# A change to a kernel

A Trainium2 kernel in raw Bass. Each change is traced through the code before it is run; then its result is given, and at the end why.

## The inputs

From the reference program:

~~~python
kernel_name = 'mk_decoder_postln_d1_seqx_r2_85cf12'
~~~

The reference program's inputs, by name, type and shape:

~~~text
x: float32 [8, 512, 512]
ctx_1024: float32 [8, 512, 512]
L0_attn_w_attn: float32 [1024, 512]
L0_attn_b_attn: float32 [1024]
L0_attn_w_k2: float32 [512, 512]
L0_attn_b_k2: float32 [512]
L0_attn_w_proj: float32 [512, 512]
L0_attn_b_proj: float32 [512]
L0_xattn_Wv: float32 [32, 32]
L0_xattn_Wk: float32 [32, 32]
L0_xattn_Wq: float32 [32, 32]
L0_xattn_Wo: float32 [512, 512]
L0_xattn_bo: float32 [512]
L0_ffn_gate_w: float32 [512, 8]
L0_ffn_w0: float32 [512, 512]
L0_ffn_b0: float32 [512]
L0_ffn_w1: float32 [512, 512]
L0_ffn_b1: float32 [512]
~~~

## The kernel

This version passes the check below. Parts that the changes do not touch are left out, as marked.

~~~python
from contextlib import ExitStack
import numpy as np
import concourse.bass as bass
from concourse import mybir
F32 = mybir.dt.float32
F32R = mybir.dt.float32r
BF16 = mybir.dt.bfloat16
ALU = mybir.AluOpType
ACT = mybir.ActivationFunctionType
AX = mybir.AxisListType.X
BATCH, SEQ, DIM, HEADS, EXPERTS = 8, 512, 512, 16, 8
P = 128
HEAD_DIM = DIM // HEADS
TILES = SEQ // P
GROUPS = DIM // P
PER = P // HEAD_DIM
NG = BATCH * GROUPS
STEPS = GROUPS * TILES
SCALE_SELF = float(HEAD_DIM) ** -0.5
SCALE_CROSS = float(DIM) ** -0.5
LEAK = 0.02
EPS = 1e-5
NEG = -1.0e30
LEAD = 5
PAUSE = 400
LAG = 2
class Flag:
    def __init__(self, sem):
        self.sem, self.count = sem, 0
class Program:
    ENGINES = ("tensor", "vector", "scalar", "gpsimd", "sync")
    def __init__(self, nc, ctx):
        self.nc, self.ctx = nc, ctx
        self.queue = {e: [] for e in self.ENGINES}
        self.waited = {e: {} for e in self.ENGINES}
    def flag(self, name):
        return Flag(self.ctx.enter_context(self.nc.semaphore(name)))
    def put(self, engine, build, waits=(), flag=None, by=1):
        seen, need = self.waited[engine], {}
        for w in waits:
            if w is not None and seen.get(w[0], 0) < w[1]:
                need[w[0]] = max(need.get(w[0], 0), w[1])
        seen.update(need)
        self.queue[engine].append((list(need.items()), build, flag, by))
        if flag is None:
            return None
        flag.count += by
        return (flag, flag.count)
    def emit(self, engine, eng):
        for need, build, flag, by in self.queue[engine]:
            for f, value in need:
                eng.wait_ge(f.sem, value)
            ins = build(eng)
            if flag is not None:
                ins.then_inc(flag.sem, by)
def build(nc, t):
    sems = ExitStack()
    with sems:
        prog = Program(nc, sems)
        shared = Shared(nc, sems, prog)
        for phase in (self_softmax_phase, self_memory_phase, cross_phase):
            with ExitStack() as ctx:
                phase(nc, ctx, prog, shared, t)
        prog.put("sync", lambda e: e.nop(), waits=shared.stores)
        with nc.Block() as block:
            for engine in Program.ENGINES:
                bind(block, prog, engine)
def bind(block, prog, engine):
    def body(eng):
        prog.emit(engine, eng)
    {"tensor": block.tensor, "vector": block.vector, "scalar": block.scalar,
     "gpsimd": block.gpsimd, "sync": block.sync}[engine](body)
class Shared:
    def __init__(self, nc, ctx, prog):
        def sb(name, shape, dt=F32):
            return ctx.enter_context(nc.sbuf_tensor(name, shape, dt))
        self.bank = [ctx.enter_context(nc.psum_tensor(f"bank{i}", [P, 512], F32)) for i in range(8)]
# ... lines 78 to 86 left out
        self.pe = {n: prog.flag(f"pe_{n}") for n in names}
        self.dve = {n: prog.flag(f"dve_{n}") for n in ("max", "split", "norm", "ln", "misc", "ffn")}
        self.act = {n: prog.flag(f"act_{n}") for n in ("exp", "evac", "misc", "ln")}
        self.pool = {n: prog.flag(f"pool_{n}") for n in ("mask", "const", "add")}
        const = self.pool["const"]
# ... lines 92 to 102 left out
def weave(*tasks):
    live = [[gen, 0.0, float(total)] for gen, total in tasks if gen is not None]
    while live:
        task = min(live, key=lambda x: x[1] / x[2])
        try:
            task[1] += next(task[0])
        except StopIteration:
            live.remove(task)
def chain(*gens):
    for gen in gens:
        yield from gen
class Background:
    def __init__(self, *gens):
        self.gen, self.ahead = chain(*gens), 0.0
    def share(self, ns):
        self.ahead -= ns
        while self.ahead < 0:
            cost = next(self.gen, None)
            if cost is None:
                return
            self.ahead += cost
            yield cost
    def rest(self):
        return self.gen
def run(gen):
    for _ in gen:
        pass
def on_pool(sh, build, waits, flag):
    sh.pool_last = sh.prog.put("gpsimd", build, waits=[*waits, sh.pool_last], flag=flag)
    return sh.pool_last
def split(prog, engine_hi, hi, lo, x, waits, flag, act_flag=None):
    if engine_hi == "scalar":
        got = prog.put("scalar", lambda e: e.activation(hi, x, ACT.Copy), waits=waits, flag=act_flag)
    else:
        got = prog.put("vector", lambda e: e.tensor_copy(hi, x), waits=waits, flag=flag)
    return prog.put("vector", lambda e: e.tensor_tensor(lo, x, hi.bitcast(F32), ALU.subtract),
                    waits=[*waits, got], flag=flag)
class Banks:
    def __init__(self, *numbers):
        self.idle = list(numbers)
    def turn(self):
        self.idle.append(self.idle.pop(0))
        return self.idle[-1]
    def hold(self):
        return self.idle.pop(0)
    def release(self, bank):
        self.idle.append(bank)
BANDS = (slice(0, 3, 2), slice(1, 3, 1), slice(0, 4, 3))
class Stacks:
    def __init__(self, nc, ctx, prog, name, operands, ring):
        self.prog, self.ring = prog, ring
        self.tile = [ctx.enter_context(nc.sbuf_tensor(f"{name}{r}", [P, operands, PER, SEQ], F32R))
                     for r in range(ring)]
        self.landed = [[prog.flag(f"{name}_landed{r}_{j}") for j in range(PER)] for r in range(ring)]
        self.shift_landed = [prog.flag(f"{name}_shift_landed{r}") for r in range(ring)]
        self.ready = {}
        self.read = [None] * ring
    def flags(self):
        return [*(f for slot in self.landed for f in slot), *self.shift_landed]
# ... lines 162 to 174 left out
def softmax_attention(sh, prog, stacks, group, kt, causal, scale, ptiles, p_free, p_ready):
    slot = group % stacks.ring
    first = kt * P if causal else 0
    q0 = min(first, SEQ - 256)
    ptile = ptiles[(group * TILES + kt) % (LAG + 1)]
    for j in range(PER):
# ... lines 181 to 184 left out
        done = prog.put("tensor", lambda e, bank=bank, j=j: e.matmul(
            bank[:, 0:SEQ - q0], kq[0:98, 1, j, kt * P:kt * P + P], kq[0:98, 0, j, q0:SEQ],
            start=True, stop=True),
            waits=[stacks.ready[(group, j)], sh.shift_ready[group], sh.bank_read[b]], flag=sh.pe["scores_t"])
        if kt == TILES - 1 and j == PER - 1:
            stacks.read[slot] = done
        got = prog.put("scalar", lambda e, bank=bank, j=j: e.activation(
# ... lines 192 to 204 left out
def add_weights(sh, group, kt, causal, ptiles, ready):
    added, new = sh.added, ptiles[(group * TILES + kt) % (LAG + 1)]
    first = kt * P if causal else 0
    out = added[:, :, first:SEQ]
    old, waits = out, [ready]
# ... lines 210 to 217 left out
def weighted_sum(sh, prog, ptile, ready, v, v_ready, kt, causal, out_bank, flag):
    first = kt * P if causal else 0
    for j in range(PER):
        rows = slice(HEAD_DIM * j, HEAD_DIM * j + HEAD_DIM)
        got = prog.put("tensor", lambda e, j=j, rows=rows: e.matmul(
            sh.bank[out_bank][rows, first:SEQ], v(j), ptile[:, j, 0:SEQ - first],
            start=(kt == 0), stop=(kt == TILES - 1), skip_group_check=True),
            waits=[ready, v_ready, sh.bank_read[out_bank] if kt == 0 else None], flag=flag)
    return got
def head_max(sh, prog, stacks, group, j, causal):
    slot, m = group % stacks.ring, sh.negmax[group % 2]
    kq = stacks.tile[slot]
    for qt in range(TILES):
        b = sh.sm_next
        sh.sm_next ^= 1
        bank = sh.bank[b]
        keys = P * (qt + 1) if causal else SEQ
        done = prog.put("tensor", lambda e, bank=bank, qt=qt, keys=keys: e.matmul(
            bank[:, 0:max(keys, 256)], kq[0:96, 0, j, qt * P:qt * P + P], kq[0:96, 1, j, 0:max(keys, 256)],
# ... lines 237 to 247 left out
        sh.bank_read[b] = got
        yield max(keys, 256) / 2.4 + (60 if causal else 0)
    sh.maxed[group] = got
def shift_rows(sh, prog, stacks, group, maxed, bank):
# ... lines 252 to 269 left out
def evacuate(sh, prog, tile, bank, ready):
    sh.bank_read[bank] = prog.put("scalar", lambda e: e.activation(tile[:, :], sh.bank[bank][:, :], ACT.Copy),
                                  waits=[ready, sh.norm["last"]], flag=sh.act["misc"])
    return sh.bank_read[bank]
def total_sums(sh, prog, group, bank):
    added = sh.added
    for j in range(PER):
        rows = slice(HEAD_DIM * j, HEAD_DIM * j + HEAD_DIM)
        sh.added_read = prog.put("tensor", lambda e, j=j, rows=rows: e.matmul(
            sh.bank[bank][rows, :], sh.ones[:, :], added[:, j, :], start=True, stop=True, skip_group_check=True),
            waits=[sh.add_done[(group, TILES - 1)], sh.copied, sh.const, sh.bank_read[bank]], flag=sh.pe["pv"])
    sh.total_ready[group] = evacuate(sh, prog, sh.norm["total"], bank, sh.added_read)
def normalise(sh, prog, norm, dense, out, ready, out_free):
    raw, total, inverse = norm["raw"], norm["total"], norm["inverse"]
    def transposed(bank, wait):
        for k in range(TILES):
            done = prog.put("tensor", lambda e, k=k: e.transpose(
                sh.bank[bank][:, k * P:k * P + P], total[:, k * P:k * P + P], sh.ident[:, :]),
                waits=[wait, sh.bank_read[bank]], flag=sh.pe["small_t"])
        return done
    bank = dense.turn()
    done = transposed(bank, ready[1])
    inv = prog.put("vector", lambda e: e.reciprocal(
        inverse[:, :], sh.bank[bank][:, :].rearrange("p (a r) -> p a r", r=HEAD_DIM)[:, :, 0]),
        waits=[done, norm["last"]], flag=sh.dve["norm"])
    sh.bank_read[bank] = inv
    wide = prog.put("vector", lambda e: e.tensor_copy(
        total[:, :].rearrange("p (a r) -> p a r", r=HEAD_DIM),
        inverse[:, :].unsqueeze(2).to_broadcast([P, TILES * PER, HEAD_DIM])), waits=[inv, done], flag=sh.dve["norm"])
    yield TILES * 53
    bank2 = dense.turn()
    done = transposed(bank2, wide)
    norm["last"] = sh.bank_read[bank2] = prog.put("vector", lambda e: e.tensor_tensor(
        out, sh.bank[bank2][:, :], raw[:, :], ALU.mult),
        waits=[done, ready[0], out_free], flag=sh.dve["norm"])
    yield TILES * 53
def open_softmax(nc, ctx, prog, sh, stacks, name):
    sb = lambda n, shape: ctx.enter_context(nc.sbuf_tensor(f"{name}_{n}", shape, F32))
    sh.negmax = [sb(f"negmax{i}", [P, PER * TILES]) for i in range(2)]
    sh.shift = [sb(f"shift{i}", [PER * TILES, 2, P]) for i in range(2)]
    sh.added, sh.added_read, sh.add_done, sh.total_ready = sb("added", [P, PER, SEQ]), None, {}, {}
    sh.copied = None
    sh.negmax_read, sh.shift_free, sh.shift_ready = [None] * 2, [None] * 2, {}
    sh.sm_next = sh.st_next = 0
    sh.norm = {"raw": sb("y_raw", [P, SEQ]), "total": sb("row_sum", [P, SEQ]),
               "inverse": sb("inverse", [P, TILES * PER]), "last": None}
    sh.maxed = {}
    for r in range(stacks.ring):
        got = on_pool(sh, lambda e, r=r: e.memset(stacks.tile[r][96:128, 1, :, :].bitcast(F32), 1.0),
                      sh.wall, sh.pool["const"])
    return got
class LayerNorm:
    def __init__(self, nc, ctx, sh, prog, name):
        sb = lambda n, s: ctx.enter_context(nc.sbuf_tensor(f"{name}_{n}", s, F32))
        self.sh, self.prog = sh, prog
        self.stats, self.mv = sb("stats", [P, TILES, 6]), sb("mv", [P, TILES, 2])
        self.rstd, self.shift, self.power = sb("rstd", [P, TILES]), sb("shift", [P, TILES]), sb("power", [P, TILES])
        self.power_ready = on_pool(sh, lambda e: e.memset(self.power[:, :], -0.5), sh.wall, sh.pool["const"])
        self.applied = None
    def statistics(self, k, r, ready):
        put, flag = self.prog.put, self.sh.dve["ln"]
        g = put("vector", lambda e: e.bn_stats(self.stats[:, k, :], r), waits=[ready, self.applied, *self.sh.wall],
                flag=flag)
        self.last = put("vector", lambda e: e.bn_aggr(self.mv[:, k, :], self.stats[:, k, :]), waits=[g], flag=flag)
    def scales(self):
        put, flag = self.prog.put, self.sh.dve["ln"]
        g = put("vector", lambda e: e.tensor_scalar(self.rstd[:, :], self.mv[:, :, 1], EPS, None, ALU.add),
                waits=[self.last], flag=flag)
        g = on_pool(self.sh, lambda e: e.tensor_tensor(self.rstd[:, :], self.rstd[:, :], self.power[:, :], ALU.pow),
                    [g], self.sh.pool["mask"])
        self.ready = put("vector", lambda e: e.scalar_tensor_tensor(
            out=self.shift[:, :], in0=self.mv[:, :, 0], scalar=-1.0, in1=self.rstd[:, :],
            op0=ALU.mult, op1=ALU.mult), waits=[g], flag=flag)
    def apply(self, k, out, r, waits=()):
        self.applied = self.prog.put("scalar", lambda e: e.activation(
            out, r, ACT.Identity, bias=self.shift[:, k:k + 1], scale=self.rstd[:, k:k + 1]),
            waits=[self.ready, *waits], flag=self.sh.act["ln"])
        return self.applied
def matmul3(prog, out, pairs, waits, flag, start=True, stop=True):
    passes = [(a[x], b[y]) for a, b in pairs for x, y in ((0, 0), (1, 0), (0, 1))]
    for i, (a, b) in enumerate(passes):
        got = prog.put("tensor", lambda e, a=a, b=b, i=i: e.matmul(
            out, a, b, start=start and i == 0, stop=stop and i == len(passes) - 1),
            waits=waits, flag=flag if i == len(passes) - 1 else None)
        if i % 3 == 2 and i < len(passes) - 1:
            yield 3 * SEQ / 2.4
    return got
def load_split_weights(prog, sh, raw, raw_flags, jobs, free):
    got = {}
    for i, (key, hi, lo, src) in enumerate(jobs):
        r = i % len(raw)
        n = hi.shape[-1]
        tile = raw[r][:, 0:n]
        landed = prog.put("sync", lambda e, tile=tile, src=src: e.dma_start(tile, src),
                          waits=[free[r], *sh.wall], flag=raw_flags[r], by=16)
        got[key] = split(prog, "vector", hi, lo, tile, [landed, *sh.wall], sh.dve["split"])
        free[r] = got[key]
    return got, free
def self_softmax_phase(nc, ctx, prog, sh, t):
    sb = lambda name, shape, dt=F32: ctx.enter_context(nc.sbuf_tensor(name, shape, dt))
    put = prog.put
    Q, K, K2 = range(3)
    w_hi, w_lo = sb("w_hi", [P, GROUPS, 3 * DIM], F32R), sb("w_lo", [P, GROUPS, 3 * DIM], F32R)
    bias = sb("bias", [P, 3 * GROUPS])
    xt_hi = [sb(f"xt_hi{i}", [P, GROUPS, SEQ], F32R) for i in range(2)]
    xt_lo = [sb(f"xt_lo{i}", [P, GROUPS, SEQ], F32R) for i in range(2)]
    raw = [sb(f"raw{i}", [P, SEQ]) for i in range(GROUPS)]
    raw_landed = [prog.flag(f"raw_landed{i}") for i in range(GROUPS)]
    stage = [sb(f"stage{i}", [P, 4, SEQ]) for i in range(2)]
    memory = sb("memory", [P, 4, SEQ])
    stacks = Stacks(nc, ctx, prog, "qk", 2, 3)
    pt = [sb(f"pt{i}", [P, PER, SEQ]) for i in range(LAG + 1)]
    v = [sb(f"v{i}", [P, TILES, P]) for i in range(2)]
    v_landed = [prog.flag(f"v_landed{i}") for i in range(2)]
    y_ar = [sb(f"y_ar{i}", [P, SEQ]) for i in range(2)]
    y_stored = [prog.flag(f"y_stored{i}") for i in range(2)]
    memory_stored = prog.flag("memory_stored")
    bias_landed = prog.flag("bqk_landed")
    ones_ready = open_softmax(nc, ctx, prog, sh, stacks, "self")
    Y, dense = 4, Banks(5, 6, 7)
    put("sync", lambda e: e.dma_start(bias[:, 0:2 * GROUPS], t["b_attn"]), flag=bias_landed, by=16)
    landed = put("sync", lambda e: e.dma_start(bias[:, 2 * GROUPS:], t["b_k2"]), flag=bias_landed, by=16)
    kscale = 0.5 * LEAK * SCALE_SELF
    bias_ready = put("vector", lambda e: e.tensor_scalar(bias[:, 2 * GROUPS:], bias[:, 2 * GROUPS:], kscale, None,
                                                         ALU.mult), waits=[landed], flag=sh.dve["misc"])
    jobs = [((w, c), w_hi[:, c, w * DIM:(w + 1) * DIM], w_lo[:, c, w * DIM:(w + 1) * DIM],
             t["w_k2_t"][c * P:c * P + P, :] if w == K2 else t["w_attn_t"][c * P:c * P + P, w * DIM:(w + 1) * DIM])
            for w in (Q, K, K2) for c in range(GROUPS)]
    xt_ready, xt_landed, xt_free = {}, {}, [None, None]
    def fetch_xt(b, c):
        xt_landed[c] = put("sync", lambda e: e.dma_start(raw[c][:, :], t["x_t"][b, c * P:c * P + P, :]),
                           waits=[raw_free[c]], flag=raw_landed[c], by=16)
    def split_xt(b, c):
        xt_ready[b] = split(prog, "vector", xt_hi[b % 2][:, c, :], xt_lo[b % 2][:, c, :], raw[c][:, :],
                            [xt_landed[c], xt_free[b % 2]], sh.dve["split"])
        raw_free[c] = xt_ready[b]
# ... lines 406 to 411 left out
    def project(g, which):
# ... lines 413 to 415 left out
        pairs = [((w_hi[:, c, col:col + P], w_lo[:, c, col:col + P]),
                  (xt_hi[b % 2][:, c, :], xt_lo[b % 2][:, c, :])) for c in range(GROUPS)]
        done = yield from matmul3(prog, sh.bank[bank][:, :], pairs,
                                  [w_ready[(which, GROUPS - 1)], xt_ready[b], sh.bank_read[bank]], sh.pe["dense"])
        if which == K2 and h == GROUPS - 1:
            xt_free[b % 2] = done
        column = bias[:, which * GROUPS + h:which * GROUPS + h + 1]
        q_hi, q_lo, k_hi, k_lo = (memory[:, i, :] for i in range(4))
        if which == K2:
# ... lines 425 to 427 left out
            dense.release(bank)
            yield PAUSE
            hi = put("vector", lambda e: e.tensor_scalar(k_hi.bitcast(F32R), k_lo, 1.0, None, ALU.add),
                     waits=[th], flag=sh.dve["split"])
# ... lines 432 to 442 left out
        dense.release(bank)
        yield PAUSE
        if which == Q:
            got = put("vector", lambda e: e.scalar_tensor_tensor(
# ... lines 447 to 454 left out
    def load_v(g):
        b, h = divmod(g, GROUPS)
        src = t["x"][b].rearrange("(k p) d -> p k d", p=P)[:, :, h * P:h * P + P]
        v_ready[g] = put("sync", lambda e: e.dma_start(v[g % 2][:, :, :], src), waits=[v_free[g % 2]],
                         flag=v_landed[g % 2], by=16)
# ... lines 460 to 462 left out
    def sums(g, kt):
        u = (g * TILES + kt) % (LAG + 1)
        rows = weighted_sum(sh, prog, pt[u], p_ready[(g, kt)],
                            lambda j: v[g % 2][:, kt, HEAD_DIM * j:HEAD_DIM * j + HEAD_DIM],
                            v_ready[g], kt, True, Y, sh.pe["pv"])
        p_free[u] = (rows, sh.add_done[(g, max(kt, 1))], sh.copied)
        if kt == TILES - 1:
            v_free[g % 2] = rows
            y_raw_ready[g] = evacuate(sh, prog, sh.norm["raw"], Y, rows)
        yield 4 * (SEQ - kt * P) / 2.4
    def outputs(g):
        b, h = divmod(g, GROUPS)
        yield from normalise(sh, prog, sh.norm, dense, y_ar[g % 2][:, :], (y_raw_ready[g], sh.total_ready[g]), y_free[g % 2])
        y_free[g % 2] = put("sync", lambda e: e.dma_start(t["y_ar"][b, h * P:h * P + P, :], y_ar[g % 2][:, :]),
                            waits=[sh.norm["last"]], flag=y_stored[g % 2], by=16)
    def maxima(g, j):
        yield from head_max(sh, prog, stacks, g, j, True)
        if j == PER - 1:
            yield PAUSE
            shift_rows(sh, prog, stacks, g, sh.maxed[g], dense.turn())
            yield 53
    put("tensor", lambda e: e.nop(), waits=[ones_ready])
    projections = Background(*(project(g, which) for g in range(NG) for which in (Q, K, K2)))
    quarter = 3 * (3 * GROUPS * SEQ / 2.4 + PAUSE) / TILES
    run(projections.share(10 * quarter))
    load_v(0)
    load_v(1)
# ... lines 490 to 492 left out
    for g in range(NG):
        for kt in range(TILES):
            u = (g * TILES + kt) % (LAG + 1)
            ahead = g * TILES + kt + LEAD
            b, step = g // GROUPS, g % GROUPS * TILES + kt
            if b + 1 < BATCH:
                if step < GROUPS:
                    fetch_xt(b + 1, step)
                if 2 <= step < 2 + GROUPS:
                    split_xt(b + 1, step - 2)
            if kt == LAG and 1 <= g and g + 1 < NG:
                load_v(g + 1)
            weave(
                (softmax_attention(sh, prog, stacks, g, kt, True, SCALE_SELF, pt, p_free[u], p_ready), 700),
                (sums(*pending.pop(0)) if len(pending) == LAG else None, 900),
                (normal.share(225) if kt >= 2 and g > 0 else None, 225),
                (maxima(*divmod(ahead, PER)) if ahead < NG * PER else None, 900),
                (projections.share(quarter), quarter),
            )
            if kt == 0 and g > 0:
                total_sums(sh, prog, g - 1, dense.turn())
                normal = Background(outputs(g - 1))
            pending.append((g, kt))
    for job in pending:
        run(sums(*job))
    total_sums(sh, prog, NG - 1, dense.turn())
    run(outputs(NG - 1))
    tail = [*y_free, memory_free[0]]
    sh.wall = [(f, f.count) for f in (*sh.pe.values(), *sh.dve.values(), *sh.act.values(), *sh.pool.values(),
                                      *stacks.flags(), *raw_landed, *v_landed) if f.count] + tail
def self_memory_phase(nc, ctx, prog, sh, t):
    sb = lambda name, shape, dt=F32: ctx.enter_context(nc.sbuf_tensor(name, shape, dt))
# ... lines 525 to 527 left out
    RING = 3
# ... lines 529 to 535 left out
    xr = sb("mxr", [P, TILES, DIM])
    xr_ready = [None]
    ln = LayerNorm(nc, ctx, sh, prog, "ln1")
    small = prog.flag("m_small_landed")
    y_landed = [prog.flag(f"m_y_landed{i}") for i in range(3)]
# ... lines 541 to 550 left out
    def load_stack(g):
        b, h = divmod(g, GROUPS)
        r = g % RING
        src = t["memory"][b, h].rearrange("(j p) o q -> p o j q", p=HEAD_DIM)
        for band, operands in enumerate(BANDS):
            rows = slice(HEAD_DIM * band, HEAD_DIM * band + HEAD_DIM)
            for o in range(2):
                one = range(4)[operands][o]
                stack_ready[g] = put("sync", lambda e, rows=rows, o=o, one=one: e.dma_start(
                    stack[r][rows, o, :, :].bitcast(F32), src[:, one, :, :]),
                    waits=[stack_read[r], *wall], flag=stack_landed[r], by=16)
    y_ready, y_free, xs_ready, xs_free = {}, [None] * 3, {}, [None] * 2
    def load_y(g):
        b, h = divmod(g, GROUPS)
        ry = g % 3
        y_ready[g] = put("sync", lambda e: e.dma_start(y_ar[ry][:, :], t["y_ar"][b, h * P:h * P + P, :]),
                         waits=[y_free[ry], *wall], flag=y_landed[ry], by=16)
        r = g % 2
        cols = slice(h * P, h * P + P)
        body = t["x"][b, 1:1 + (TILES - 1) * P, cols].rearrange("(k p) d -> p k d", p=P)
        put("sync", lambda e: e.dma_start(xs[r][:, 0:TILES - 1, :], body),
            waits=[xs_free[r], xs_zero], flag=xs_landed[r], by=16)
        rest = t["x"][b, 1 + (TILES - 1) * P:SEQ, cols]
        xs_ready[g] = put("sync", lambda e: e.dma_start(xs[r][0:P - 1, TILES - 1, :], rest),
                          waits=[xs_free[r]], flag=xs_landed[r], by=16)
    e_ready, e_free = {}, [None] * 2
    def values(g):
        bank = dense.turn()
        for k in range(TILES):
            done = put("tensor", lambda e, k=k: e.transpose(
                sh.bank[bank][:, k * P:k * P + P], y_ar[g % 3][:, k * P:k * P + P], sh.ident[:, :]),
                waits=[y_ready[g], sh.bank_read[bank]], flag=sh.pe["small_t"])
        e_ready[g] = put("vector", lambda e: e.tensor_tensor(
            ev[g % 2][:, :, :].rearrange("p k d -> p (k d)"), xs[g % 2][:, :, :].rearrange("p k d -> p (k d)"),
            sh.bank[bank][:, :], ALU.subtract),
            waits=[done, xs_ready[g], e_free[g % 2], *wall], flag=sh.dve["misc"])
        sh.bank_read[bank] = xs_free[g % 2] = e_ready[g]
        yield TILES * 53
    m_ready, m_free = {}, [None] * (LAG + 1)
    st_next = [0]
    def memory_scores(g, kt):
        u, first = (g * TILES + kt) % (LAG + 1), kt * P
        q0 = min(first, SEQ - 256)
        kq = stack[g % RING]
        for j in range(PER):
            b = st_next[0]
            st_next[0] = (b + 1) % 4
            done = put("tensor", lambda e, b=b, j=j: e.matmul(
                sh.bank[b][:, 0:SEQ - q0], kq[0:96, 1, j, first:first + P], kq[0:96, 0, j, q0:SEQ],
                start=True, stop=True),
                waits=[stack_ready[g], sh.bank_read[b]], flag=sh.pe["scores_t"])
            got = put("scalar", lambda e, b=b, j=j: e.activation(
                mt[u][:, j, 0:SEQ - first], sh.bank[b][:, first - q0:SEQ - q0], ACT.Copy, scale=0.5 * SCALE_SELF),
                waits=[done, m_free[u], *wall], flag=sh.act["exp"])
            sh.bank_read[b] = got
            if j < PER - 1:
                yield (SEQ - q0) / 2.4
        if kt == TILES - 1:
            stack_read[g % RING] = done
        m_ready[(g, kt)] = on_pool(sh, lambda e: e.affine_select(
            out=mt[u][:, :, 0:P], in_=mt[u][:, :, 0:P], compare_op=ALU.is_ge, fill=0.0, base=-1,
            pattern=[[0, PER], [1, P]], channel_multiplier=-1), [got], sh.pool["mask"])
        yield (SEQ - q0) / 2.4
    ysum_ready, ysum_free = {}, [None] * 2
    def memory_sums(g, kt):
        b, h = divmod(g, GROUPS)
        u = (g * TILES + kt) % (LAG + 1)
        got = weighted_sum(sh, prog, mt[u], m_ready[(g, kt)],
                           lambda j: ev[g % 2][:, kt, HEAD_DIM * j:HEAD_DIM * j + HEAD_DIM],
                           e_ready[g], kt, True, Y2, sh.pe["pv"])
        m_free[u] = got
        yield PER * (SEQ - kt * P) / 2.4
        if kt < TILES - 1:
            return
        e_free[g % 2] = got
        n = put("vector", lambda e: e.tensor_tensor(y[b % 2][:, h, :], sh.bank[Y2][:, :], y_ar[g % 3][:, :], ALU.add),
                waits=[got, y_ready[g], ysum_free[b % 2], *wall], flag=sh.dve["norm"])
        sh.bank_read[Y2] = y_free[g % 3] = ysum_ready[b] = n
    xr_free = [None]
    def fetch_residual(b):
        xr_ready[0] = put("sync", lambda e: e.dma_start(xr[:, :, :], t["x"][b].rearrange("(k p) d -> p k d", p=P)),
                          waits=[xr_free[0], *wall], flag=xr_landed, by=16)
    def project_out(b, k):
        bank = dense.hold()
        x = xr[:, k, :]
        for c in range(GROUPS):
            done = put("tensor", lambda e, c=c: e.matmul(
                sh.bank[bank][:, :], y[b % 2][:, c, k * P:k * P + P], wp[:, c, :],
                start=(c == 0), stop=(c == GROUPS - 1)),
                waits=[ysum_ready[b], small_ready, sh.bank_read[bank]], flag=sh.pe["dense"])
            if c < GROUPS - 1:
                yield 4 * SEQ / 2.4
        if k == TILES - 1:
            ysum_free[b % 2] = done
        got = put("vector", lambda e: e.scalar_tensor_tensor(
            out=x, in0=bproj[:, :], scalar=2.0, in1=x, op0=ALU.mult, op1=ALU.add),
            waits=[xr_ready[0], small_ready], flag=sh.dve["misc"])
        got = put("vector", lambda e: e.tensor_tensor(x, sh.bank[bank][:, :], x, ALU.add),
                  waits=[done, got], flag=sh.dve["misc"])
        sh.bank_read[bank] = got
        dense.release(bank)
        ln.statistics(k, x, got)
        yield 4 * SEQ / 2.4
        if k < TILES - 1:
            return
        ln.scales()
        yield 2 * PAUSE
        for i in range(TILES):
            got = ln.apply(i, xr[:, i, :], xr[:, i, :])
            yield 1
        xr_free[0] = put("sync", lambda e: e.dma_start(t["x1"][b].rearrange("(k p) d -> p k d", p=P), xr[:, :, :]),
                         waits=[got], flag=x1_stored, by=16)
    OUTPUT_SHARE = (TILES * GROUPS * 4 * SEQ / 2.4 + 2 * PAUSE + TILES) / (STEPS - 2)
    load_y(0)
    load_stack(0)
    load_stack(1)
    run(values(0))
    pending = []
    for g in range(NG):
        b, h = divmod(g, GROUPS)
        for kt in range(TILES):
            if kt == 0 and g + 1 < NG:
                load_y(g + 1)
            if kt == 0 and g + 2 < NG:
                load_stack(g + 2)
            step = h * TILES + kt
            if step == 1 and b > 0:
                fetch_residual(b - 1)
                outputs = Background(*(project_out(b - 1, k) for k in range(TILES)))
            weave(
                (memory_scores(g, kt), 700),
                (memory_sums(*pending.pop(0)) if len(pending) == LAG else None, 900),
                (values(g + 1) if kt == 3 and g + 1 < NG else None, 200),
                (outputs.share(OUTPUT_SHARE) if step > 1 and b > 0 else None, OUTPUT_SHARE),
            )
            pending.append((g, kt))
    for job in pending:
        run(memory_sums(*job))
    fetch_residual(BATCH - 1)
    for k in range(TILES):
        run(project_out(BATCH - 1, k))
    sh.wall = [(f, f.count) for f in (*sh.pe.values(), *sh.dve.values(), *sh.act.values(), *sh.pool.values(),
                                      *stack_landed, *y_landed, *xs_landed, xr_landed, x1_stored,
                                      small) if f.count]
def cross_phase(nc, ctx, prog, sh, t):
    sb = lambda name, shape, dt=F32: ctx.enter_context(nc.sbuf_tensor(name, shape, dt))
    put = prog.put
    wall = sh.wall
    wo = sb("wo", [P, GROUPS, DIM])
    a_hi, a_lo = sb("a_hi", [P, P], F32R), sb("a_lo", [P, P], F32R)
    e_hi = sb("exp_hi", [P, 2, GROUPS, DIM], F32R)
    e_lo = sb("exp_lo", [P, 2, GROUPS, DIM], F32R)
    gate_hi, gate_lo = sb("gate_hi", [P, GROUPS, EXPERTS], F32R), sb("gate_lo", [P, GROUPS, EXPERTS], F32R)
    gate_raw = sb("gate_raw", [P, GROUPS, EXPERTS])
    bo = sb("bo", [P, DIM])
    be = sb("bias_exp", [P, 2, DIM])
    raw_landed = [prog.flag(f"craw_landed{i}") for i in range(2)]
    stacks = Stacks(nc, ctx, prog, "cqk", 2, 3)
    stage = sb("cstage", [P, 4, SEQ])
    pt = [sb(f"cpt{i}", [P, PER, SEQ]) for i in range(LAG + 1)]
    v = [sb(f"cv{i}", [P, TILES, P]) for i in range(2)]
    v_landed = [prog.flag(f"cv_landed{i}") for i in range(2)]
    y = sb("cy", [P, GROUPS, SEQ])
    x1 = [sb(f"cx1_{i}", [P, TILES, DIM]) for i in range(2)]
    x1_landed = [prog.flag(f"cx1_landed{i}") for i in range(2)]
    x1t = sb("x1t", [P, 2, SEQ], F32R)
    x2 = sb("x2", [P, TILES, DIM])
    raw, fold = [x2[:, i, :] for i in range(2)], x2[:, 2, 0:3 * P].rearrange("p (i n) -> p i n", i=3)
    x2t_hi, x2t_lo = sb("x2t_hi", [P, GROUPS, SEQ], F32R), sb("x2t_lo", [P, GROUPS, SEQ], F32R)
    tanh = [sb(f"tanh{i}", [P, DIM]) for i in range(2)]
    lt = sb("logits_t", [EXPERTS, SEQ])
    lg = sb("logits", [P, TILES, EXPERTS])
    gs = {n: sb(f"gate_{n}", [P, TILES]) for n in ("max", "sum", "rest", "keep0", "keep1", "w0", "w1")}
    ge = sb("gate_exp", [P, TILES, EXPERTS])
    gb = sb("gate_beats", [P, TILES, EXPERTS])
    ln2 = LayerNorm(nc, ctx, sh, prog, "ln2")
    ln3 = LayerNorm(nc, ctx, sh, prog, "ln3")
    out_stored = prog.flag("out_stored")
    small = prog.flag("c_small_landed")
    k_landed = prog.flag("c_keys_landed")
    ones_ready = open_softmax(nc, ctx, prog, sh, stacks, "cross")
    Y, dense = 4, Banks(5, 6, 7)
    zero = on_pool(sh, lambda e: e.memset(fold[:, :, :], 0.0), wall, sh.pool["const"])
    for i, name in enumerate(("wq", "wk", "wv")):
        for j in range(PER):
            d = slice(HEAD_DIM * j, HEAD_DIM * j + HEAD_DIM)
            put("sync", lambda e, i=i, d=d, name=name: e.dma_start(fold[d, i, d], t[name]),
                waits=[zero, *wall], flag=small, by=16)
    put("sync", lambda e: e.dma_start(bo[:, :], t["bo"].partition_broadcast(P)), flag=small, by=16)
    put("sync", lambda e: e.dma_start(be[:, 0, :], t["b0"].partition_broadcast(P)), flag=small, by=16)
    put("sync", lambda e: e.dma_start(be[:, 1, :], t["b1"].partition_broadcast(P)), flag=small, by=16)
    small_ready = put("sync", lambda e: e.dma_start(
        gate_raw[:, :, :], t["gate_w"].rearrange("(c p) n -> p c n", p=P)), flag=small, by=16)
    bank = dense.turn()
    done = put("tensor", lambda e, bank=bank: e.matmul(sh.bank[bank][:, 0:P], fold[:, 0, :], fold[:, 1, :],
                                                       start=True, stop=True),
               waits=[small_ready, *wall], flag=sh.pe["dense"])
    a_ready = split(prog, "vector", a_hi[:, :], a_lo[:, :], sh.bank[bank][:, 0:P], [done, *wall], sh.dve["split"])
# ... lines 749 to 763 left out
    def load_expert(i, c):
        r = c % 2
        landed = put("sync", lambda e: e.dma_start(raw[r], t[f"w{i}_t"][c * P:c * P + P, :]),
                     waits=[raw_free[r], *wall], flag=raw_landed[r], by=16)
        raw_free[r] = split(prog, "vector", e_hi[:, i, c, :], e_lo[:, i, c, :], raw[r], [landed],
                            sh.dve["split"])
        return raw_free[r]
    x1_ready, x1_used, x1_free = {}, {}, [None, None]
    def load_x1(b):
        x1_ready[b] = put("sync", lambda e: e.dma_start(
            x1[b % 2][:, :, :], t["x1"][b].rearrange("(k p) d -> p k d", p=P)),
            waits=[x1_free[b % 2], *wall], flag=x1_landed[b % 2], by=16)
    stage_free, x1t_free, keys_here = [()], [None], {}
    v_ready, v_free = {}, [None, None]
    def fetch_keys(g):
        b, h = divmod(g, GROUPS)
        keys_here[g] = put("sync", lambda e: e.dma_start(stage[:, 3, :], t["ctx_t"][b, h * P:h * P + P, :]),
                           waits=[*stage_free[0], *wall], flag=k_landed, by=16)
    def load_values(g):
        b, h = divmod(g, GROUPS)
        src = t["ctx"][b].rearrange("(k p) d -> p k d", p=P)[:, :, h * P:h * P + P]
        v_ready[g] = put("sync", lambda e: e.dma_start(v[g % 2][:, :, :], src), waits=[v_free[g % 2], *wall],
                         flag=v_landed[g % 2], by=16)
    def queries(g):
# ... lines 788 to 795 left out
                  waits=[done, x1t_free[0], *wall], flag=sh.act["evac"])
        got = put("vector", lambda e: e.tensor_tensor(x1t[:, 1, :], sh.bank[bank][:, :],
                                                      x1t[:, 0, :].bitcast(F32), ALU.subtract),
                  waits=[got, x1t_free[0]], flag=sh.dve["split"])
        sh.bank_read[bank] = got
        yield 450
        bank2 = dense.turn()
        done = yield from matmul3(prog, sh.bank[bank2][:, :], [((a_hi[:, :], a_lo[:, :]), (x1t[:, 0, :], x1t[:, 1, :]))],
                       [a_ready, got, sh.bank_read[bank2]], sh.pe["dense"])
        x1t_free[0] = done
        q_hi, q_lo, k_hi, k_lo = (stage[:, i, :] for i in range(4))
        split(prog, "vector", k_hi.bitcast(F32R), k_lo.bitcast(F32R), k_lo, [keys_here[g]], sh.dve["split"])
        hi = put("scalar", lambda e: e.activation(q_hi.bitcast(F32R), sh.bank[bank2][:, :], ACT.Copy),
                 waits=[done, *stage_free[0]], flag=sh.act["evac"])
        staged = put("vector", lambda e: e.tensor_tensor(q_lo.bitcast(F32R), sh.bank[bank2][:, :], q_hi, ALU.subtract),
                     waits=[hi, *stage_free[0]], flag=sh.dve["split"])
        sh.bank_read[bank2] = staged
        stage_free[0] = stacks.load(g, stage, staged)
        yield 3 * SEQ / 2.4
    p_free, p_ready = [()] * (LAG + 1), {}
    y_ready, y_free, y_raw_ready = {}, [None], {}
    def sums(g, kt):
        u = (g * TILES + kt) % (LAG + 1)
        rows = weighted_sum(sh, prog, pt[u], p_ready[(g, kt)],
                            lambda j: v[g % 2][:, kt, HEAD_DIM * j:HEAD_DIM * j + HEAD_DIM],
                            v_ready[g], kt, False, Y, sh.pe["pv"])
        p_free[u] = (rows, sh.add_done[(g, max(kt, 1))])
        if kt == TILES - 1:
            v_free[g % 2] = rows
            y_raw_ready[g] = evacuate(sh, prog, sh.norm["raw"], Y, rows)
        yield 4 * SEQ / 2.4
    def outputs(g):
        b, h = divmod(g, GROUPS)
        yield from normalise(sh, prog, sh.norm, dense, y[:, h, :], (y_raw_ready[g], sh.total_ready[g]), y_free[0])
        y_ready[b] = sh.norm["last"]
    def maxima(g, j):
        yield from head_max(sh, prog, stacks, g, j, False)
        if j == PER - 1:
            yield PAUSE
            shift_rows(sh, prog, stacks, g, sh.maxed[g], dense.turn())
            yield 53
    x2_ready, x2_free, x2t_ready, x2t_free = {}, [None], {}, [None]
    def project_out(b, k):
        bank = dense.hold()
        x = x1[b % 2][:, k, :]
        biased = on_pool(sh, lambda e: e.tensor_tensor(x, x, bo[:, :], ALU.add), [small_ready, x1_used[b]],
                         sh.pool["mask"])
        for c in range(GROUPS):
            done = put("tensor", lambda e, c=c: e.matmul(
                sh.bank[bank][:, :], y[:, c, k * P:k * P + P], wo[:, c, :],
                start=(c == 0), stop=(c == GROUPS - 1)),
                waits=[y_ready[b], wo_ready, sh.bank_read[bank]], flag=sh.pe["dense"])
            if c < GROUPS - 1:
                yield 4 * SEQ / 2.4
        if k == TILES - 1:
            y_free[0] = done
        got = put("vector", lambda e: e.tensor_tensor(x, sh.bank[bank][:, :], x, ALU.add),
                  waits=[done, biased], flag=sh.dve["misc"])
        sh.bank_read[bank] = got
        dense.release(bank)
        ln2.statistics(k, x, got)
        yield 4 * SEQ / 2.4
        if k < TILES - 1:
            return
        ln2.scales()
        yield 2 * PAUSE
        for i in range(TILES):
            got = ln2.apply(i, x2[:, i, :], x1[b % 2][:, i, :], [x2_free[0]])
            yield 1
        x2_ready[b] = x1_free[b % 2] = got
    def transpose_x2(b, c):
        bank = dense.turn()
        for k in range(TILES):
            done = put("tensor", lambda e, k=k: e.transpose(
                sh.bank[bank][:, k * P:k * P + P], x2[:, k, c * P:c * P + P], sh.ident[:, :]),
                waits=[x2_ready[b], sh.bank_read[bank]], flag=sh.pe["small_t"])
        hi = put("scalar", lambda e: e.activation(x2t_hi[:, c, :], sh.bank[bank][:, :], ACT.Copy),
                 waits=[done, x2t_free[0], *wall], flag=sh.act["evac"])
        x2t_ready[b] = put("vector", lambda e: e.tensor_tensor(
            x2t_lo[:, c, :], sh.bank[bank][:, :], x2t_hi[:, c, :].bitcast(F32), ALU.subtract),
            waits=[hi, x2t_free[0]], flag=sh.dve["split"])
        sh.bank_read[bank] = x2t_ready[b]
        yield TILES * 53 + PAUSE
    gates_ready = {}
    gate_last, gate_used = [None], [None]
    def gates(b):
        bank = dense.hold()
        pairs = [((gate_hi[:, c, :], gate_lo[:, c, :]), (x2t_hi[:, c, :], x2t_lo[:, c, :])) for c in range(GROUPS)]
        done = yield from matmul3(prog, sh.bank[bank][0:EXPERTS, :], pairs, [gate_ready, x2t_ready[b], sh.bank_read[bank]],
                       sh.pe["dense"])
        got = put("scalar", lambda e: e.activation(lt[:, :], sh.bank[bank][0:EXPERTS, :], ACT.Copy),
                  waits=[done, gate_last[0], *wall], flag=sh.act["evac"])
        sh.bank_read[bank] = got
        dense.release(bank)
        yield 2 * PAUSE
        bank2 = dense.turn()
        for k in range(TILES):
            done = put("tensor", lambda e, k=k: e.transpose(
                sh.bank[bank2][:, k * EXPERTS:(k + 1) * EXPERTS], lt[:, k * P:k * P + P],
                sh.ident[0:EXPERTS, 0:EXPERTS]),
                waits=[got, sh.bank_read[bank2]], flag=sh.pe["small_t"])
        dv = lambda f, *w: put("vector", f, waits=w, flag=sh.dve["ffn"])
        g = dv(lambda e: e.tensor_copy(lg[:, :, :].rearrange("p k x -> p (k x)"),
                                       sh.bank[bank2][:, 0:TILES * EXPERTS]), done, gate_used[0])
        sh.bank_read[bank2] = g
        col = lambda n: gs[n][:, :]
        wide = lambda ap, n=EXPERTS: ap.unsqueeze(2).to_broadcast([P, TILES, n])
        g = dv(lambda e: e.reduce_max(col("max"), lg[:, :, :], AX), g)
        g = dv(lambda e: e.tensor_tensor(ge[:, :, :], lg[:, :, :], wide(col("max")), ALU.subtract), g)
        yield 2 * PAUSE
        x = put("scalar", lambda e: e.activation(ge[:, :, :], ge[:, :, :], ACT.Exp), waits=[g], flag=sh.act["misc"])
        yield 2 * PAUSE
        g = dv(lambda e: e.reduce_sum(col("rest"), ge[:, :, :], AX), x)
        g = dv(lambda e: e.reciprocal(col("sum"), col("rest")), g)
        g = dv(lambda e: e.reduce_max(col("rest"), lg[:, :, 1:EXPERTS], AX), g)
        g = dv(lambda e: e.tensor_tensor(col("keep0"), lg[:, :, 0], col("rest"), ALU.is_ge), g)
        g = dv(lambda e: e.tensor_tensor(gb[:, :, :], lg[:, :, :], wide(lg[:, :, 1]), ALU.is_gt), g)
        g = dv(lambda e: e.tensor_tensor(gb[:, :, 0], lg[:, :, 0], lg[:, :, 1], ALU.is_ge), g)
        g = dv(lambda e: e.reduce_sum(col("rest"), gb[:, :, :], AX), g)
        g = dv(lambda e: e.tensor_scalar(col("keep1"), col("rest"), 1.0, 0.5, ALU.is_equal, ALU.mult), g)
        g = dv(lambda e: e.tensor_scalar(col("keep0"), col("keep0"), 0.5, None, ALU.mult), g)
        for i in (0, 1):
            g = dv(lambda e, i=i: e.tensor_tensor(col(f"w{i}"), ge[:, :, i], col("sum"), ALU.mult), g)
            g = dv(lambda e, i=i: e.tensor_tensor(col(f"w{i}"), col(f"w{i}"), col(f"keep{i}"), ALU.mult), g)
        gates_ready[b] = gate_last[0] = g
        yield 3 * SEQ / 2.4
    z_free, tanh_free, x2_added = [None], [None, None], {}
    def expert(b, k, i):
        bank = dense.hold()
        pairs = [((x2t_hi[:, c, k * P:k * P + P], x2t_lo[:, c, k * P:k * P + P]),
                  (e_hi[:, i, c, :], e_lo[:, i, c, :])) for c in range(GROUPS)]
        done = yield from matmul3(prog, sh.bank[bank][:, :], pairs, [exp_ready, x2t_ready[b], sh.bank_read[bank]], sh.pe["dense"])
        if k == TILES - 1 and i == 1:
            x2t_free[0] = done
        z, r = zt[:, :], i
        g = put("vector", lambda e: e.tensor_tensor(z, sh.bank[bank][:, :], be[:, i, :], ALU.add),
                waits=[done, small_ready, z_free[0]], flag=sh.dve["ffn"])
        sh.bank_read[bank] = g
        dense.release(bank)
        yield PAUSE
        a = put("scalar", lambda e: e.activation(tanh[r][:, :], z, ACT.Tanh, scale=0.5), waits=[g, tanh_free[r]],
                flag=sh.act["evac"])
        yield 2 * PAUSE
        g = put("vector", lambda e: e.scalar_tensor_tensor(out=tanh[r][:, :], in0=tanh[r][:, :], scalar=1.0, in1=z,
                                                           op0=ALU.add, op1=ALU.mult), waits=[a], flag=sh.dve["ffn"])
        z_free[0] = g
        yield 2 * PAUSE
        w = gs[f"w{i}"][:, k:k + 1]
        g = put("scalar", lambda e: e.activation(tanh[r][:, :], tanh[r][:, :], ACT.Copy, scale=w),
                waits=[g, gates_ready[b]], flag=sh.act["evac"])
        gate_used[0] = g
        yield PAUSE
        tanh_free[r] = g = on_pool(sh, lambda e: e.tensor_tensor(x2[:, k, :], x2[:, k, :], tanh[r][:, :], ALU.add),
                                   [g, x2t_ready[b]], sh.pool["mask"])
        yield 3 * SEQ / 2.4
        if i == 0 and k > 0:
            ln3.statistics(k - 1, x2[:, k - 1, :], x2_added[k - 1])
        x2_added[k] = g
        if i == 0 or k < TILES - 1:
            return
        yield 4 * PAUSE
        ln3.statistics(k, x2[:, k, :], g)
        ln3.scales()
        yield 2 * PAUSE
        for n in range(TILES):
            got = ln3.apply(n, x2[:, n, :], x2[:, n, :])
            yield 1
        x2_free[0] = put("sync", lambda e: e.dma_start(t["out"][b].rearrange("(k p) d -> p k d", p=P), x2[:, :, :]),
                         waits=[got], flag=out_stored, by=16)
    zt = sb("z", [P, DIM])
    PROJECT_SHARE, FEED_SHARE = 4900, 3900
    projected, fed = {}, {}
    def after(b, step):
        if step == 4:
            projected[b] = Background(*(project_out(b, k) for k in range(TILES)))
            fed[b] = Background(*(transpose_x2(b, c) for c in range(GROUPS)), gates(b),
                                *(expert(b, k, i) for k in range(TILES) for i in (0, 1)))
        if 4 <= step < 6:
            return projected[b].share(PROJECT_SHARE), PROJECT_SHARE
        if step == 6:
            return projected[b].rest(), PROJECT_SHARE
        if 8 <= step < STEPS + 4:
            return fed[b].share(FEED_SHARE), FEED_SHARE
        if step == STEPS + 4:
            return fed[b].rest(), FEED_SHARE
        return None, 0
    load_x1(0)
    put("tensor", lambda e: e.nop(), waits=[ones_ready])
    for g in range(2):
        load_values(g)
        fetch_keys(g)
        run(queries(g))
    fetch_keys(2)
    for n in range(LEAD):
        run(maxima(*divmod(n, PER)))
    pending = []
    for g in range(NG):
        b, h = divmod(g, GROUPS)
        for kt in range(TILES):
            step, ahead = h * TILES + kt, g * TILES + kt + LEAD
            u = (g * TILES + kt) % (LAG + 1)
            if b == 0 and h < 2:
                exp_ready = x2_free[0] = load_expert(h, kt)
            if kt == LAG and g >= 1 and g + 1 < NG:
                load_values(g + 1)
            if kt == 1 and g + 3 < NG:
                fetch_keys(g + 3)
            if step == 7 and b + 1 < BATCH:
                load_x1(b + 1)
            weave(
                (softmax_attention(sh, prog, stacks, g, kt, False, SCALE_CROSS, pt, p_free[u], p_ready), 860),
                (sums(*pending.pop(0)) if len(pending) == LAG else None, 950),
                (maxima(*divmod(ahead, PER)) if ahead < NG * PER else None, 900),
                (queries(g + 2) if kt == 0 and g + 2 < NG else None, 900),
                (normal.share(225) if kt >= 2 and g > 0 else None, 225),
                after(b - 1, step) if b > 0 else (None, 0),
                after(b - 2, step + STEPS) if b > 1 else (None, 0),
            )
            if kt == 0 and g > 0:
                total_sums(sh, prog, g - 1, dense.turn())
                normal = Background(outputs(g - 1))
            pending.append((g, kt))
    for job in pending:
        run(sums(*job))
    total_sums(sh, prog, NG - 1, dense.turn())
    run(outputs(NG - 1))
    for b in (BATCH - 2, BATCH - 1):
        if b == BATCH - 1:
            after(b, 4)
            run(projected[b].rest())
        run(fed[b].rest())
    sh.stores = [(out_stored, out_stored.count)]
SCRATCH = {"y_ar": [BATCH, DIM, SEQ], "memory": [BATCH, GROUPS, P, 4, SEQ], "x1": [BATCH, SEQ, DIM]}
def kernel(x, ctx_1024, L0_attn_w_attn, L0_attn_b_attn, L0_attn_w_k2, L0_attn_b_k2, L0_attn_w_proj,
           L0_attn_b_proj, L0_xattn_Wv, L0_xattn_Wk, L0_xattn_Wq, L0_xattn_Wo, L0_xattn_bo,
           L0_ffn_gate_w, L0_ffn_w0, L0_ffn_b0, L0_ffn_w1, L0_ffn_b1):
    import concourse.bacc as bacc
    from concourse.bass_utils import run_bass_kernel_spmd
    def c(a):
        return np.ascontiguousarray(a)
    def columns(bias):
        return c(np.asarray(bias).reshape(-1, P).T)
# ... lines 1038 to 1051 left out
    t = {n: nc.dram_tensor(f"in_{n}", list(a.shape), F32, kind="ExternalInput").ap() for n, a in arrays.items()}
    for n, shape in SCRATCH.items():
        t[n] = nc.dram_tensor(f"scratch_{n}", shape, F32, kind="Internal").ap()
    t["out"] = nc.dram_tensor("out", [BATCH, SEQ, DIM], F32, kind="ExternalOutput").ap()
# ... lines 1056 to 1059 left out
~~~

## The check

Each version is built for the chip and then run in the instruction-level simulator with its race detector on. The run must end, and the outputs must be finite and agree with the reference within bounds. A version can fail by a data race, a semaphore race, a deadlock, NaN or inf, wrong values, a read of memory that it has not written, or a refusal by the build. The simulator fills memory that was never written with NaN and refuses most reads of bytes that still belong to an earlier tile. The race detector takes semaphore waits and drains, with what follows from them, as order. Queue order serves between TensorE's matmuls and transposes, except in the row-tile case below; on another engine it does not order a compute instruction's write after an earlier compute instruction's read, whatever the distance. It also counts as data races, when nothing orders them, two engines on one PSUM bank and 32-partition quadrant, reads included; two matmuls from different row tiles of one tiling mode into one bank and quadrant; and two Pool instructions in which different Q7 cores both read or both write the same 16 partitions, the cores being counted from each operand's start partition. A wait on an engine's compute instruction covers its earlier compute instructions. Most reads of SBUF or PSUM bytes last written under another tensor's name are refused, padding included.

## Change 1, to the kernel above

~~~diff
--- before.py
+++ after.py
@@ -337,6 +337,7 @@
                 waits=[self.last], flag=flag)
         g = on_pool(self.sh, lambda e: e.tensor_tensor(self.rstd[:, :], self.rstd[:, :], self.power[:, :], ALU.pow),
                     [g], self.sh.pool["mask"])
+        yield 2 * PAUSE
         self.ready = put("vector", lambda e: e.scalar_tensor_tensor(
             out=self.shift[:, :], in0=self.mv[:, :, 0], scalar=-1.0, in1=self.rstd[:, :],
             op0=ALU.mult, op1=ALU.mult), waits=[g], flag=flag)
@@ -653,8 +654,8 @@
         yield 4 * SEQ / 2.4
         if k < TILES - 1:
             return
-        ln.scales()
-        yield 2 * PAUSE
+        yield from ln.scales()
+        yield PAUSE
         for i in range(TILES):
             got = ln.apply(i, xr[:, i, :], xr[:, i, :])
             yield 1
@@ -857,8 +858,8 @@
         yield 4 * SEQ / 2.4
         if k < TILES - 1:
             return
-        ln2.scales()
-        yield 2 * PAUSE
+        yield from ln2.scales()
+        yield PAUSE
         for i in range(TILES):
             got = ln2.apply(i, x2[:, i, :], x1[b % 2][:, i, :], [x2_free[0]])
             yield 1
@@ -955,8 +956,8 @@
             return
         yield 4 * PAUSE
         ln3.statistics(k, x2[:, k, :], g)
-        ln3.scales()
-        yield 2 * PAUSE
+        yield from ln3.scales()
+        yield PAUSE
         for n in range(TILES):
             got = ln3.apply(n, x2[:, n, :], x2[:, n, :])
             yield 1
~~~

### Trace

1. Hunks in order.
 - `LayerNorm.scales`: gains `yield 2 * PAUSE` between the Pool `pow` on `rstd` and the Vector write of `shift`, so it becomes a generator. Touches `rstd`, `shift`, `mv`, `self.ready`, `dve_ln`, `pool_mask`.
 - `self_memory_phase.project_out`: `yield from ln.scales()`, then `yield PAUSE`. Touches `xr`, the x1 store and the `outputs` budget.
 - `cross_phase.project_out`: same with `ln2`; touches `x2`, `x1`.
 - `expert`: same with `ln3`; touches `x2`, `out`.

2. Hunk 1: are any callers left that make the generator and never run it? All three printed calls use `yield from`, so each body runs. While it is suspended, could `self.ready` be read old? `ln.apply` follows `yield from` in the same generator, after `self.ready` is set. The `shift` operation still waits `[g]`, the Pool result. Operands are unchanged, so legality holds.

3. Hunk 2 costs. `PAUSE` is 400. Formerly the tail of batch work yielded 800, then four 1s. Now it yields 800, 400, then four 1s. The budget `OUTPUT_SHARE = (TILES * GROUPS * 4 * SEQ / 2.4 + 2 * PAUSE + TILES) / (STEPS - 2)` is unchanged: (13653.33 + 800 + 4) / 14 = 1032.67. Is the generator still exhausted?

4. Run `share` by hand. It is called when `step > 1`, steps 2 to 15, 14 calls.
 - Call 1: ahead = -1032.67, two yields of 853.33, ahead = 674.
 - After call 13 the budget spent is 13424.67. Fifteen costs give 12800, too few; sixteen give 13653.33, so ahead = 228.67. The sixteenth yield is the one after `ln.statistics(3, x, got)`.
 - Call 14 (step 15): ahead = -804. The next resume issues the `rstd` add and `pow` and yields 800: ahead = -4. The next writes `shift` and yields 400: ahead = 396, and `while self.ahead < 0` stops.
 The generator now stands before the `ln.apply` loop. In the old code total cost equalled total budget exactly, so the final store was reached by the last bit of floating rounding; since that version passes, the remainder was evidently below zero. The new margin of 396 is not a rounding matter.

5. Who resumes it? At batch b+1, step 0 the condition `step > 1` is false. At step 1, `outputs = Background(*(project_out(b - 1, k) ...))` replaces it, with no `rest()`. So for batches 0 to 6 the four applies and the `t["x1"][b]` store are never issued. Batch 7 uses `run(project_out(...))` and is complete.

6. Consequence for `xr`. `xr_free[0]` is set only by the dropped store, so it stays `None`. `fetch_residual(1)` (g = 8, kt = 1) waits `[xr_free[0], *wall]`, and the wall belongs to the previous phase. It overwrites all of `xr`, whose slice 3 was read by batch 0's `bn_stats` (k = 3, put at g = 7, kt = 2). Does another Sync wait order them?
 - `load_y(9)` at g = 8, kt = 0 waits `y_free[0]`, the Vector add of group 6, put at g = 7, kt = 1, hence before that `bn_stats`; and `xs_free[1]`, which is `e_ready[7]`, put at g = 6, kt = 3.
 - `load_stack(10)` waits `stack_read[1]`, the PE scores of (7, 3). Those wait on ACT through `sh.bank_read[b]`, and ACT on `m_free`, a PE event. Other PE work up to then waits `m_ready[(7, 1)]`, issued before the `pow`, and `sh.bank_read` of dense banks, whose latest Vector reader can be the k = 3 add, ahead of its `bn_stats`.
 The bank list for `dense` is in left-out lines, but no bank read follows that `bn_stats`. Nothing printed orders this DMA write after the `bn_stats` read. The Trainium skill's DMA page leaves ordering to semaphores, and the engines run independently.

7. Second consequence: `load_x1(0)` in the cross phase reads `t["x1"][0]`, which is Internal DRAM that nobody has written. NaN would flow on, or the read be refused. It lies a whole phase later than step 6.

8. Hunk 3: `projected[b]` gets `.rest()` at step 6, so the extra 400 drains there. Steps 4 and 5 share, step 6 finishes, and `fed` starts at step 8. It closes at `return projected[b].rest(), PROJECT_SHARE`.

9. Hunk 4: `fed[b]` is drained by `.rest()` at `STEPS + 4`, before the next batch's step 8; the last two batches use `run(fed[b].rest())`. `ln3` is therefore not entered twice.

10. Weighing: the dropped tail of `project_out` follows from fixed arithmetic, on every schedule. It is met first as the unguarded refill of `xr` against Vector's `bn_stats`, in the memory phase; unwritten `x1` read as NaN comes later. The forecast is a data race, with NaN or an unwritten read the runner-up.

Verdict before the run: it fails with a data race (chance of passing: 3 in 100).

### Result

The version failed with a data race.

~~~text
RaceCondition: Single-core race (core 0)
WRITE(mxr) without proper synchronization with prior op READ(mxr) which is DVE instruction #1047, but this WRITE is only synchronized with DVE instructions through #1044. The current op is SDMA packets on HWDGE queue of SP (qSPDynamicHW) engines 0,1,2,3,4,5,6,7,8,9,10,11,12,13,14,15 (#689 on engine 0).
Prior Instruction I-14532 : DVE BNStats wait:S[dve_misc]>=81 out=[dt.float32@ln1_stats_set+18:[[24, 128], [1, 6]]] in=[dt.float32@mxr_set+1536:[[2048, 128], [1, 512]]]  update:S[dve_ln]++1
Current Instruction I-25824 :  SP DMACopy out=[dt.float32@mxr_set:[[2048, 128], [512, 4], [1, 512]]] in=[dt.float32@in_x_set+262144:[[512, 128], [65536, 4], [1, 512]]] queue=qSPDynamicHW mode=Copy oob_is_err=True cce_op=AluOpType.bypass single_packet=False ant_dge_precooked=True  update:S[m_xr_landed]+=16
~~~

## Trying a fix

Steps 4 to 6 hold: DVE instruction #1047 is the k = 3 BNStats reading mxr at +1536, and #1044 is as far as the refill by SP #689 is ordered. OUTPUT_SHARE needs the third PAUSE, plus slack against rounding, so the x1 store is put.

~~~diff
--- before.py
+++ after.py
@@ -662,5 +662,5 @@
         xr_free[0] = put("sync", lambda e: e.dma_start(t["x1"][b].rearrange("(k p) d -> p k d", p=P), xr[:, :, :]),
                          waits=[got], flag=x1_stored, by=16)
-    OUTPUT_SHARE = (TILES * GROUPS * 4 * SEQ / 2.4 + 2 * PAUSE + TILES) / (STEPS - 2)
+    OUTPUT_SHARE = (TILES * GROUPS * 4 * SEQ / 2.4 + 3 * PAUSE + 2 * TILES) / (STEPS - 2)
     load_y(0)
     load_stack(0)
~~~

Fourteen shares now total 14861.33 against costs of 14857.33. After the last yield of 1, `ahead` is about -4, so the generator resumes once more and puts the store; `xr_free[0]` then guards the refill and `x1` is written for every batch. The split `scales` stays. The new interleaving keeps the shift write's wait on Pool, and the cross phase drains through `rest()`. The left-out lines are the remaining risk. Chance of passing: 94 in 100.

The patched version passed the check.

The run confirms that the patch removes the race; it was not run on a chip. It is a cure: the x1 stores are issued again for every batch, and all of the change is kept. It adds no wait, but completion rests on a margin of 4 in the budget, with no `rest()` before `outputs` is replaced. `normal.share(225)` has the same shape, 450 against 424.

## Why change 1 failed

The rule comes from the code's own scheduler: work in a generator that is replaced or dropped before it ends is never issued. Before the change the store was issued, and its wait on the last apply protected `xr` through `xr_free[0]`. A chip is harmed too: the failing code never issues those stores, and the Trainium skill's page "DMA: Bandwidth & Descriptors" gives ordering through completion semaphores.

The trace in hindsight. Steps 4 to 6 decided it. One clause of step 6 is false: "no bank read follows that `bn_stats`". The subtraction of `values(8)`, put at g = 7, kt = 3, reads a dense bank after it; no wait of the Sync queue before `fetch_residual(1)` covers that subtraction, so the conclusion holds. The try's "Steps 4 to 6 hold" passes over that clause. Step 6 leaned on the left-out bank list of `dense`; the message settles that doubt with "only synchronized with DVE instructions through #1044". Step 4's rounding in the old code is an inference from its pass. Step 7's unwritten `x1` was not reached, since the race stopped the version; the patched version lacks that fault, because its larger budget lets the stores be issued.

To carry over. When a change adds a yield to a generator that is fed by a fixed cost budget, add up the new costs against the budget and check that the budget exceeds them or that something drains the remainder before the generator is replaced or dropped. Instructions left behind in it are never issued, and the waits that hang on them vanish.
